# A change to a kernel

A Trainium2 kernel in raw Bass. Each change is traced through the code before it is run; then its result is given, and at the end why.

## The inputs

From the reference program:

~~~python
kernel_name = 'mk_gnn_ffn_d4_gnn_r8_9f68f3'
~~~

The reference program's inputs, by name, type and shape:

~~~text
x: float32 [2500, 256]
src: int32 [80000]
dst: int32 [80000]
L0_gnn_W_l: float32 [256, 256]
L0_gnn_W_r: float32 [256, 256]
L0_gnn_b_r: float32 [256]
L0_ffn_Wr: float32 [256, 8]
L0_ffn_br: float32 [8]
L0_ffn_W1: float32 [8, 256, 512]
L0_ffn_b1: float32 [8, 512]
L0_ffn_W2: float32 [8, 512, 256]
L0_ffn_b2: float32 [8, 256]
L0_ffn_gamma: float32 [256]
L0_ffn_beta: float32 [256]
L1_gnn_W: float32 [256, 256]
L1_gnn_b: float32 [256]
L1_gnn_gamma: float32 [256]
L1_gnn_beta: float32 [256]
L1_ffn_router_w1: float32 [256, 128]
L1_ffn_router_b1: float32 [128]
L1_ffn_router_w2: float32 [128, 6]
L1_ffn_router_b2: float32 [6]
L1_ffn_expert_w1: float32 [6, 256, 256]
L1_ffn_expert_b1: float32 [6, 256]
L1_ffn_expert_w2: float32 [6, 256, 256]
L1_ffn_expert_b2: float32 [6, 256]
L1_ffn_expert_w3: float32 [6, 256, 256]
L1_ffn_expert_b3: float32 [6, 256]
L2_gnn_W1: float32 [256, 1024]
L2_gnn_b1: float32 [1024]
L2_gnn_W2: float32 [1024, 256]
L2_gnn_b2: float32 [256]
L2_ffn_gamma: float32 [256]
L2_ffn_beta: float32 [256]
L2_ffn_Wr: float32 [256, 8]
L2_ffn_br: float32 [8]
L2_ffn_W1: float32 [8, 256, 512]
L2_ffn_b1: float32 [8, 512]
L2_ffn_W2: float32 [8, 512, 256]
L2_ffn_b2: float32 [8, 256]
L3_gnn_W: float32 [256, 64]
L3_gnn_Wl: float32 [4, 64]
L3_gnn_Wr: float32 [4, 64]
L3_gnn_b: float32 [64]
L3_ffn_Wr: float32 [256, 8]
L3_ffn_br: float32 [8]
L3_ffn_W1: float32 [8, 256, 256]
L3_ffn_b1: float32 [8, 256]
L3_ffn_g1: float32 [8, 256]
L3_ffn_be1: float32 [8, 256]
L3_ffn_m1: float32 [8, 256]
L3_ffn_v1: float32 [8, 256]
L3_ffn_W2: float32 [8, 256, 256]
L3_ffn_b2: float32 [8, 256]
L3_ffn_g2: float32 [8, 256]
L3_ffn_be2: float32 [8, 256]
L3_ffn_m2: float32 [8, 256]
L3_ffn_v2: float32 [8, 256]
L3_ffn_Wo: float32 [8, 256, 256]
L3_ffn_bo: float32 [8, 256]
~~~

## The kernel

This version passes the check below. Parts that the changes do not touch are left out, as marked.

~~~python
from contextlib import ExitStack
import concourse.bass as bass
from concourse import mybir
F32 = mybir.dt.float32
F32R = mybir.dt.float32r
F16 = mybir.dt.float16
I32 = mybir.dt.int32
ALU = mybir.AluOpType
ACT = mybir.ActivationFunctionType
AX = mybir.AxisListType
P = 128
N = 2500
D = 256
DK = D // P
NT = -(-N // P)
NP = NT * P
BLK = 512
NB = NP // BLK
TB = BLK // P
# ... lines 20 to 47 left out
class Steps:
    def __init__(self, eng, sem, base=0):
        self.eng, self.sem, self.n = eng, sem, base
    def step(self, ins):
        ins.then_inc(self.sem, 1)
        self.n = self.n + 1
    def join(self, ins):
        self.step(ins)
        self.eng.wait_ge(self.sem, self.n)
# ... lines 57 to 63 left out
    sem = nc.alloc_semaphore
# ... lines 65 to 199 left out
def stats_steps(own, dve, st, mean, var, tmp, twice):
    own.step(dve.tensor_tensor(mean, st[:, :, 1], st[:, :, 4], ALU.add))
    own.step(dve.tensor_tensor(tmp, st[:, :, 1], st[:, :, 4], ALU.subtract))
    own.join(dve.tensor_tensor(var, st[:, :, 2], st[:, :, 5], ALU.add))
    own.step(dve.tensor_scalar(mean, mean, 0.5, None, ALU.mult))
    own.step(dve.tensor_scalar(var, var, 1.0 / D, None if twice else EPS, ALU.mult, *(() if twice else (ALU.add,))))
    own.join(dve.tensor_tensor(tmp, tmp, tmp, ALU.mult))
    own.join(dve.scalar_tensor_tensor(var, tmp, 0.25, var, ALU.mult, ALU.add))
    if twice:
        own.join(dve.tensor_scalar(var, var, 1.0 + EPS, EPS * EPS, ALU.mult, ALU.add))
def prepare(nc, m, mats, all_stored, ahead):
    sem = nc.alloc_semaphore
    dve_own, root, spread, diag, copied, topped, top_turned = (
        sem(f"deg_{s}") for s in ("dve", "root", "spread", "diag", "copied", "topped", "top_turned"))
    loaded, w_turned, w_copied = (sem(f"wturn_{s}") for s in ("loaded", "turned", "copied"))
    x_turned, x_copied, ahead_in = sem("x_turned"), sem("x_copied"), sem("first_block_in")
    consts, flagged, ranked, picked, numbered, indexed, fetched, kept, stored, written = (
        sem(f"spare_{s}") for s in ("consts", "flagged", "ranked", "picked", "numbered", "indexed", "fetched",
                                    "kept", "stored", "rows_written"))
# ... lines 219 to 275 left out
            def turn_x(n):
                b, k = divmod(n, DK)
                if n >= 4:
                    pe.wait_ge(x_copied, n - 3)
                for q in range(TB):
                    mm = pe.transpose(tps[:, n % 4, q * P:(q + 1) * P], m.xn[:, b * TB + q, k * P:(k + 1) * P], m.ident[:, :])
                mm.then_inc(x_turned, 1)
# ... lines 283 to 383 left out
    sem = nc.alloc_semaphore
    built, slot_free = sem("onehots_built"), sem("onehots_used")
    x_own, want_root, root = sem("x_stats"), sem("x_var"), sem("x_root")
    high_out, rest_mm, low_out = sem("high_copied"), sem("high_taken"), sem("low_copied")
    turned, row_out = sem("counts_turned"), sem("counts_copied")
    high_stored, low_stored, row_stored = ([sem(f"{n}_stored{u}") for u in range(2)] for n in ("high", "low", "row"))
# ... lines 390 to 575 left out
def phase_norm(nc, m, name, src, out, outT=None, gamma=None, beta=None, scale=None, finish=None, kept=None, twice=False,
               ahead=None):
    sem = nc.alloc_semaphore
    dve_own, want_root, root, rooted, normed, ready = (
        sem(f"{name}_{s}") for s in ("dve", "want_root", "root", "rooted", "normed", "ready"))
# ... lines 581 to 676 left out
def phase_gather(nc, m, name, y, kind, first, row=None, w=None, w_self=None, bias=None, gamma=None, beta=None, kept=None, ahead=None, bn=None):
    sem = nc.alloc_semaphore
# ... lines 679 to 682 left out
    with (
# ... lines 684 to 698 left out
        nc.psum_tensor(f"{name}_nps", [P, DK, BLK], F32) as nps,
# ... lines 700 to 707 left out
        TURN_AT = 18 if kind == "loop" else 14
        want_root, root, off_made, scaled, ready, turned, turned_out, affine_in, stored = (
            sem(f"{name}_{n}") for n in ("want_root", "root", "off_made", "scaled", "ready", "turned", "turned_out",
                                         "affine_in", "stored"))
# ... lines 712 to 881 left out
            def stats(b, i, src):
                cut = slice(b * TB, (b + 1) * TB)
                for t in range(b * TB, (b + 1) * TB):
                    own.step(dve.bn_stats(st[:, i, t, :], src[:, t, :]))
                dve.wait_ge(own.sem, own.n)
                mean, var, tmp = (stat[:, i, j, cut] for j in range(3))
                stats_steps(own, dve, st[:, i, cut, :], mean, var, tmp, False)
                dve.sem_inc(want_root, 1)
                dve.wait_ge(root, b * ROOTS + i + 1)
                own.join(dve.reciprocal(tmp, var))
                return mean, tmp
            def scale_x(b, i):
                for t in range(b * TB, (b + 1) * TB):
                    dve.tensor_scalar(x_out[:, t, :], m.x[:, t, :], stat[:, i, 0, t:t + 1], stat[:, i, 2, t:t + 1],
                                      ALU.subtract, ALU.mult).then_inc(ready, 1)
# ... lines 897 to 948 left out
def softmax_steps(own, dve, exp, lg, top, tmp, T, EX):
    def wide(a):
        return a.unsqueeze(2).to_broadcast([P, T, EX])
    own.join(dve.tensor_reduce(top, lg, AX.X, ALU.max))
    own.join(dve.tensor_tensor(lg, lg, wide(top), ALU.subtract))
    exp()
    own.join(dve.tensor_reduce(tmp, lg, AX.X, ALU.add))
    own.join(dve.reciprocal(tmp, tmp))
    own.join(dve.tensor_tensor(lg, lg, wide(tmp), ALU.mult))
# ... lines 958 to 983 left out
def weight_views(m, widths):
    flat, at, views = m.xn[:, :, :].rearrange("p t d -> p (t d)"), 0, []
    for w_in, w_out in zip([D] + widths, widths + [D]):
        size = 2 * (w_in // P) * w_out
        views.append(flat[:, at:at + size].rearrange("p (u k n) -> p u k n", u=2, k=w_in // P))
        at += size
    return views
def phase_routed(nc, m, name, kind, EX, wr, br, widths, mats, biases, bout, func, RB, held, wr1=None, br1=None):
    sem = nc.alloc_semaphore
    r = Mem()
    r.EX, r.RB, r.held, r.func, r.mats = EX, RB, held, func, mats
    r.NH = NH = len(widths)
    NL = NH + 1
    r.outs = outs = widths + [D]
# ... lines 998 to 1006 left out
    loaded, dve_own, want_exp, exped, logits, pe_hid, act_hid, consts = (
        sem(f"{name}_{s}") for s in ("loaded", "dve", "want_exp", "exped", "logits", "pe_hid", "act_hid", "consts"))
# ... lines 1009 to 1013 left out
    r.w_in = [[sem(f"{name}_w{i}_in{u}") for u in range(2)] for i in range(NL)]
    KR = 1 if kind == "mlp" else DK
# ... lines 1016 to 1021 left out
    with ExitStack() as ctx:
        sb = lambda n, shape, dt=F32: ctx.enter_context(nc.sbuf_tensor(f"{name}_{n}", shape, dt))
# ... lines 1024 to 1028 left out
        with ExitStack() as wctx:
# ... lines 1030 to 1033 left out
            with ExitStack() as rctx:
                rb = lambda n, shape, dt=F32: rctx.enter_context(nc.sbuf_tensor(f"{name}_{n}", shape, dt))
# ... lines 1036 to 1250 left out
def routed_blocks(nc, m, name, r, pair_w):
    sem = nc.alloc_semaphore
    EX, RT, RB, NBK, NH, FT, KT = r.EX, r.RT, r.RB, r.NBK, r.NH, r.FT, r.KT
    XB, YB = 4, 2
# ... lines 1255 to 1257 left out
    PARTS = ((0, 0), (0, 1), (1, 0))
    x_in, y_put = [sem(f"{name}_x_in{i}") for i in range(XB)], [sem(f"{name}_y_put{i}") for i in range(YB)]
    turned, x_high, x_low, y_mm, y_out = (sem(f"{name}_{s}") for s in ("turned", "x_high", "x_low", "y_mm", "y_out"))
    h_mm, h_act, h_low = ([sem(f"{name}_{s}{i}") for i in range(NH)] for s in ("h_mm", "h_act", "h_low"))
    w_high, w_low = ([sem(f"{name}_{s}{i}") for i in range(NH + 1)] for s in ("w_high", "w_low"))
# ... lines 1263 to 1276 left out
    with ExitStack() as ctx:
        sb = lambda n, shape, dt=F32: ctx.enter_context(nc.sbuf_tensor(f"{name}_{n}", shape, dt))
        x_parts = [sb(f"x_{s}", [P, 2, DK, RB], F32R) for s in ("high", "low")]
        h_parts = [[sb(f"h{i}_{s}", [P, 2, FT[i], RB], F32R) for s in ("high", "low")] for i in range(NH)]
# ... lines 1281 to 1286 left out
        x_rows, y_rows = sb("x_rows", [P, XB, RT, D]), sb("y_rows", [P, YB, RT, D])
# ... lines 1288 to 1290 left out
        y_ps = ctx.enter_context(nc.psum_tensor(f"{name}_yps", [P, 2, BLK // D, D], F32))
        with nc.Block() as block:
# ... lines 1293 to 1313 left out
            def _(pool):
# ... lines 1315 to 1326 left out
                ahead = NH + XB
# ... lines 1328 to 1335 left out
            def _(pe):
# ... lines 1337 to 1350 left out
                def layer(i, b):
                    src, low = (x_parts, x_low) if i == 0 else (h_parts[i - 1], h_low[i - 1])
# ... lines 1353 to 1410 left out
            def _(dve):
# ... lines 1412 to 1433 left out
                own = Steps(dve, own_sem)
                for b in range(HB):
# ... lines 1436 to 1443 left out
                    dve.sem_inc(summed[b], 1)
def phase_experts(nc, m, name, EX, func, widths, mats, biases, dest, picked=False, bn=None, loaded=0, dense=None, row=None):
    sem = nc.alloc_semaphore
# ... lines 1447 to 1449 left out
    NL = NH + 1
    YC, HC = TB + 1, FT[-1] + 1
    w_in = [sem(f"{name}_w_in{u}") for u in range(2)]
# ... lines 1453 to 1456 left out
    x_high, x_low = sem(f"{name}_x_high"), sem(f"{name}_x_low")
    w_high, w_low = ([sem(f"{name}_{s}{u}") for u in range(2)] for s in ("w_high", "w_low"))
    h_low = [sem(f"{name}_h{i}_low") for i in range(NH)]
    if picked:
        RX, wr, br, bout = picked
        r_loaded, r_dve, r_pe, want_exp, exped, mean_in, w_ready, w_turned, mixed, picks_made = (
            sem(f"{name}_{s}") for s in ("r_loaded", "r_dve", "r_pe", "want_exp", "exped", "mean_in", "w_ready", "w_turned",
                                         "mixed", "picks_made"))
    if dense:
        wr, br, bout = dense
# ... lines 1467 to 1472 stand in the diff
        xT_flat = m.xT[:, :, :].rearrange("p k n -> p (k n)")
        w_sb, h_sb, h_at = weight_views(m, widths), [], 0
        o_flat = m.o[:, :, :].rearrange("p t d -> p (t d)")
        h_home = o_flat if dense else xT_flat
# ... lines 1477 to 1481 left out
        x_parts = [sb(f"x_{s}", [P, DK, NP], F32R) for s in ("high", "low")]
        w_parts = [[sb(f"w{i}_{s}", [P, 2, KT[i], outs[i]], F32R) for s in ("high", "low")] for i in range(NL)]
        h_parts = [[sb(f"h{i}_{s}", [P, 2, FT[i], BLK], F32R) for s in ("high", "low")] for i in range(NH)]
        PARTS = ((0, 0), (0, 1), (1, 0))
        if picked:
            r = Mem()
            wr_sb, br_sb = sb("wr", [P, DK, RX]), sb("br", [P, RX])
            lg, wd, mean = sb("lg", [P, 1, RX]), sb("wd", [P, 1, RX]), sb("mean", [P, DK])
            spare = m.xn[:, :, :].rearrange("p t d -> p (t d)")[:, NT * D - 1024:]
            bo_sb, mean_w, w_row = spare[:, 0:D], spare[:, D:2 * D].rearrange("p (k n) -> p k n", k=DK), spare[:, 2 * D:2 * D + P]
            r.m1, r.i1, r.m2, r.i2, r.d, r.w1, r.w2, r.tmp = (
                sb(n, [P, 1])[:, :] for n in ("m1", "i1", "m2", "i2", "d", "rw1", "rw2", "tmp"))
            r.hot1, r.hot2, r.rest = (sb(n, [P, 1, RX])[:, :, :] for n in ("hot1", "hot2", "rest"))
# ... lines 1495 to 1500 stand in the diff
            return min(BLK, N - b * BLK)
        h_ps = [ctx.enter_context(nc.psum_tensor(f"{name}_hps{i}", [P, FT[i], BLK], F32)) for i in range(NH)]
# ... lines 1503 to 1511 stand in the diff
                e = e2 * 2 + u
                if picked:
                    e = eng.value_load(m.picks[0:1, u:u + 1], min_val=0, max_val=RX - 1)
                if not isinstance(e2, int) or e2:
                    eng.wait_ge(y_mm, (e - 1) * (NB * TB) + YC)
                if isinstance(e2, int) and not picked and u < loaded:
                    eng.sem_inc(w_in[u], 16 * NL)
                else:
                    for i in range(NL):
                        eng.dma_start(w_sb[i][:, u, :, :], mats[i](e)).then_inc(w_in[u], 16)
                if bn is None:
                    for i in range(NH):
                        eng.dma_start(b_sb[i][:, u, 0, :], biases[i](e), allow_slow_non_contiguous=True).then_inc(b_in[u], 16)
                else:
                    for i in range(NH):
                        eng.dma_start(b_sb[i][:, u, :, :], bn[i][:, :, ds(e * FT[i], FT[i])]).then_inc(b_in[u], 16)
        first_low = 1
        def low_weights(eng, e2, u, lo, hi=NL):
            eng.wait_ge(w_high[u], e2 * NL + hi)
            for i in range(lo, hi):
                eng.tensor_tensor(w_parts[i][1][:, u, :, :], w_sb[i][:, u, :, :], w_parts[i][0][:, u, :, :].bitcast(F32),
                                  ALU.subtract).then_inc(w_low[u], 1)
        @block.sync
        def _(sp):
            if picked:
                sp.dma_start(wr_sb[:, :, :], rows(wr)).then_inc(r_loaded, 16)
# ... lines 1538 to 1547 stand in the diff
                sp.dma_start(bo_sb[0:EX, :], bout).then_inc(bo_in, 16)
            if pairs > 1:
                with sp.Fori(1, pairs) as e2:
# ... lines 1551 to 1557 stand in the diff
                for b in range(NB):
                    xv = m.x[:, b * TB:(b + 1) * TB, :]
                    pool.tensor_tensor(xv, xv, row_sb[:, :].unsqueeze(1).to_broadcast([P, TB, D]), ALU.add)
            if pairs > 1:
                with pool.Fori(1, pairs) as e2:
                    for u in range(2):
                        low_weights(pool, e2, u, 0)
        @block.tensor
        def _(pe):
            def layer0(e2, v):
# ... lines 1568 to 1574 stand in the diff
                    pe.wait_ge(h_act[0], n * FT[0] + (f + 1))
                    for k in range(DK):
                        for j, (w, x) in enumerate(PARTS):
                            mm = pe.matmul(h_ps[0][:, f, 0:width(b)], w_parts[0][w][:, u, k, f * P:(f + 1) * P],
                                           x_parts[x][:, k, b * BLK:b * BLK + width(b)],
                                           start=(k == 0 and j == 0), stop=(k == DK - 1 and j == 2))
                    mm.then_inc(h_mm[0], 1)
# ... lines 1582 to 1587 stand in the diff
                    for k in range(FT[0]):
                        for j, (w, h) in enumerate(PARTS):
                            mm = pe.matmul(h_ps[1][:, f, 0:width(b)], w_parts[1][w][:, u, k, f * P:(f + 1) * P],
                                           h_parts[0][h][:, v % 2, k, 0:width(b)],
                                           start=(k == 0 and j == 0), stop=(k == FT[0] - 1 and j == 2))
                    mm.then_inc(h_mm[1], 1)
# ... lines 1594 to 1607 stand in the diff
                        for j, (h, w) in enumerate(PARTS):
                            mm = pe.matmul(y_ps[0:tokens, q, 0:D], h_parts[-1][h][:, v % 2, k, q * P:q * P + tokens],
# ... lines 1610 to 1624 stand in the diff
                mm.then_inc(wt_made, 1)
            def mix_biases(v):
                lo, hi = mixed_tiles(v)
                pe.wait_ge(w_turned, (hi - 1) // TB + 1)
                pe.wait_ge(bo_in, 16)
                for i in range(hi - lo):
                    mm = pe.matmul(y_ps[:, i, D:2 * D], wT[:, lo + i, :], bo_sb[0:EX, :], start=True, stop=True)
                mm.then_inc(mixed, 1)
            def pair(e2, more, routing=False):
                for v in range(per_pair):
                    if NH == 2:
# ... lines 1636 to 1641 stand in the diff
                        mix_biases(v)
                    if v + 1 < per_pair:
# ... lines 1644 to 1651 stand in the diff
                pe.wait_ge(r_loaded, 48)
                pe.wait_ge(mean_in, 1)
                for k in range(DK):
                    mm = pe.matmul(logits, mean_w[:, k, :], wr_sb[:, k, :], start=(k == 0), stop=(k == DK - 1))
                mm.then_inc(r_pe, 1)
                pe.wait_ge(w_ready, 1)
                pe.transpose(y_ps[0:RX, 1, D:D + P], wd[:, 0, :], m.ident[:, :]).then_inc(r_pe, 1)
                pe.wait_ge(w_turned, 1)
                pe.matmul(mix, w_row[0:RX, :], bo_sb[0:RX, :], start=True, stop=True).then_inc(mixed, 1)
# ... lines 1661 to 1666 stand in the diff
                    pair(0, True, True)
                with pe.Fori(1 if dense else 0, pairs - 1) as e2:
# ... lines 1669 to 1671 left out
        def _(act):
            for i in range(NH):
                act.sem_inc(h_act[i], FT[i])
            def hidden(i, e2, v):
# ... lines 1676 to 1683 left out
                for f in range(FT[i]):
                    act.wait_ge(h_mm[i], n * FT[i] + (f + 1 + (HC if i else 0)))
                    bias = b_sb[i][:, u, 0, f:f + 1]
                    scale = 1.0 if bn is None else b_sb[i][:, u, 1, f:f + 1]
                    act.wait_ge(h_low[i], n * FT[i] + (f + 1))
                    w = width(b)
                    act.activation(h_sb[i][:, f, 0:w], h_ps[i][:, f, 0:w], func, bias=bias, scale=scale)
                    act.activation(h_parts[i][0][:, v % 2, f, 0:w], h_ps[i][:, f, 0:w], func, bias=bias,
                                   scale=scale).then_inc(h_act[i], 1)
            def high_weights(e2, u):
                act.wait_ge(w_in[u], (e2 + 1) * (16 * NL))
                for i in range(NL):
# ... lines 1696 to 1701 stand in the diff
                act.activation(wT[:, b * TB:(b + 1) * TB, :].rearrange("p (a i) n -> p a (i n)", a=2),
                               y_ps[0:EX, 2:4, D:2 * D], ACT.Copy).then_inc(w_turned, 1)
            def pair(e2, more, routing=False):
# ... lines 1705 to 1719 stand in the diff
                        high_weights(e2 + 1, 0)
            if picked:
                act.activation(x_parts[0][:, 1, 0:N], m.xT[:, 1, 0:N], ACT.Copy, accum_out=mean[:, 1:2]).then_inc(x_high, 1)
                act.activation(x_parts[0][:, 0, 0:N], m.xT[:, 0, 0:N], ACT.Copy).then_inc(x_high, 1)
                for i, ap in enumerate((lg[:, :, :], lg[:, :, :], r.d)):
                    act.wait_ge(want_exp, i + 1)
# ... lines 1726 to 1740 stand in the diff
                with act.Fori(1 if dense else 0, pairs - 1) as e2:
                    pair(e2, True)
            pair(pairs - 1, False)
        @block.vector
        def _(dve):
            if not picked:
                dve.sem_inc(y_add, TB)
            for i in range(NH):
                dve.sem_inc(h_low[i], FT[i])
            own = Steps(dve, sem(f"{name}_dve"))
            if picked:
                r_own = Steps(dve, r_dve)
                asked = [0]
                def exp():
                    dve.sem_inc(want_exp, 1)
                    asked[0] += 1
                    dve.wait_ge(exped, asked[0])
                L, no = lg[:, :, :], m.expert_no[:, 0:1, 0:RX]
                r_own.join(dve.tensor_reduce(mean[:, 0:1], m.xT[:, 0, 0:N], AX.X, ALU.add))
                dve.wait_ge(x_high, 1)
                r_own.join(dve.tensor_scalar(mean[:, :], mean[:, :], 1.0 / N, None, ALU.mult))
                dve.tensor_copy(mean_w[:, :, :], mean[:, :].unsqueeze(2).to_broadcast([P, DK, P])).then_inc(mean_in, 1)
                dve.wait_ge(r_loaded, 48)
# ... lines 1764 to 1775 left out
                dve.sem_inc(picks_made, 1)
                top2_weights(r_own, dve, exp, r)
                r_own.step(dve.tensor_tensor(r.hot1, r.hot1, r.w1.unsqueeze(2).to_broadcast([P, 1, RX]), ALU.mult))
                r_own.step(dve.tensor_copy(m.pair_w[:, 0:1], r.w1))
                r_own.step(dve.tensor_copy(m.pair_w[:, 1:2], r.w2))
                r_own.join(dve.tensor_tensor(r.hot2, r.hot2, r.w2.unsqueeze(2).to_broadcast([P, 1, RX]), ALU.mult))
                dve.tensor_tensor(wd[:, :, :], r.hot1, r.hot2, ALU.add).then_inc(w_ready, 1)
                dve.wait_ge(x_high, 2)
            def x_rest(b):
# ... lines 1785 to 1811 stand in the diff
                d = dest[:, lo:hi, :]
                dve.tensor_tensor(d, y_ps[:, 0:hi - lo, D:2 * D], d, ALU.add).then_inc(added, 1)
                dve.wait_ge(added, v - MIX_AT[0] + 1)
            if picked:
                low_weights(dve, 0, 0, 0, first_low)
# ... lines 1817 to 1820 left out
                dve.sem_inc(y_add, TB)
            def low(i, e2, v):
                n = e2 * per_pair + v
                for f in range(FT[i]):
                    dve.wait_ge(h_act[i], (n + 1) * FT[i] + (f + 1))
                    w = width(v % NB)
                    dve.tensor_tensor(h_parts[i][1][:, v % 2, f, 0:w], h_sb[i][:, f, 0:w],
                                      h_parts[i][0][:, v % 2, f, 0:w].bitcast(F32), ALU.subtract).then_inc(h_low[i], 1)
            def pair(e2, more, routing=False):
                for v in range(per_pair):
                    u, b = v // NB, v % NB
                    n = e2 * per_pair + v
                    if routing and v in MIX_AT:
# ... lines 1834 to 1845 stand in the diff
                        tokens = min(P, width(b) - q * P)
                        if picked:
                            w = m.pair_w[0:tokens, u:u + 1]
                        elif dense:
                            w = m.wd[0:tokens, t, ds(e2 * 2 + u, 1)]
                        else:
                            w = m.ones[0:tokens, 0:1]
# ... lines 1853 to 1864 stand in the diff
    IT = H // GRP * NB
    QN = NT // 4
    RING, ARING, PARTS = 13, 4, 4
    first = N - (NT - 1) * P
    CAP = EXP_TOP - 3.0
    sem = nc.alloc_semaphore
    w_in, xl_mm, xl_out, el_mm, el_out, el_kept, xl_done, own_sem, consts = (
        sem(f"att_{n}") for n in ("w_in", "xl_mm", "xl_out", "el_mm", "el_out", "el_kept", "xl_done", "dve", "consts"))
    peaks, peaks_turned, peak_diag, peak_mm, picked, placed, spare_mm, ask, told = (
        sem(f"att_{n}") for n in ("peaks", "peaks_turned", "peak_diag", "peak_mm", "picked", "placed", "spare_mm", "ask",
                                  "told"))
    weighted, high_done, low_done = sem("att_weighted"), sem("att_high"), sem("att_low")
    masked, used, plain_a, used_plain, evicted, acc_read, fin_done, exp_done, tail = (
        sem(f"att_{n}") for n in ("masked", "mask_used", "plain_a", "plain_used", "evicted", "acc_read", "fin",
# ... lines 1879 to 1884 stand in the diff
            return ctx.enter_context(nc.sbuf_tensor(f"att_{n}", shape, dt))
        w_sb = sb("w", [P, DK, DO])
# ... lines 1887 to 1894 left out
        S = sb("masked", [P, RING, BLK], F32R)
        o, fin, neg = sb("o", [P, TB, GRP, DA]), sb("fin", [P, TB, GRP, DO]), sb("neg", [P, TB, GRP, DO])
        rs = sb("rs", [P, 2, TB, GRP])
        ps = ctx.enter_context(nc.psum_tensor("att_ps", [P, 8, BLK], F32))
# ... lines 1899 to 1906 left out
        at = NT * (2 * DA + H + DA)
# ... lines 1908 to 1920 left out
        with nc.Block() as block:
# ... lines 1922 to 1997 left out
            def _(dve):
# ... lines 1999 to 2024 left out
                top = ps[:, 1, 0:H]
# ... lines 2026 to 2042 left out
                def low(i):
# ... lines 2044 to 2053 left out
        with nc.Block() as block:
# ... lines 2055 to 2066 left out
            def _(dve):
# ... lines 2068 to 2079 left out
                def finish(it):
                    g, c = it // NB, it % NB
                    v = sums[:, it % 2, :, :, :]
                    pos = v[:, :, 1:GRP + 1, :]
                    every = v[:, :, 0, :].rearrange("p q (h w) -> p q h w", h=GRP)
                    sf = s_f[:, c * TB:(c + 1) * TB, g * GRP:(g + 1) * GRP]
                    ov = o[:, :, :, :]
                    dve.wait_ge(evicted, it * (GRP + 1) + GRP + 1)
                    own.join(dve.tensor_tensor(ov, pos[:, :, :, 0:DA], pos[:, :, :, DA:2 * DA], ALU.add))
                    yield
                    own.join(dve.tensor_tensor(ov, ov, pos[:, :, :, 2 * DA:3 * DA], ALU.subtract))
                    yield
                    own.join(dve.tensor_tensor(ov, ov, pos[:, :, :, 3 * DA:4 * DA], ALU.subtract))
                    yield
                    own.join(dve.tensor_tensor(ov, ov, every[:, :, :, 0:DA], ALU.add))
                    yield
                    own.join(dve.tensor_tensor(ov, ov, every[:, :, :, DA:2 * DA], ALU.add))
                    dve.sem_inc(acc_read, 1)
                    yield
                    own.join(dve.tensor_tensor(rs[:, 0, :, :], o[:, :, :, DO], sf, ALU.mult))
                    yield
                    own.join(dve.tensor_scalar(rs[:, 0, :, :], rs[:, 0, :, :], 1e-12, None, ALU.max))
                    yield
                    own.join(dve.reciprocal(rs[:, 1, :, :], rs[:, 0, :, :]))
                    yield
                    dve.tensor_tensor(rs[:, 1, :, :], rs[:, 1, :, :], sf, ALU.mult).then_inc(rs_made, 1)
                    yield
                    yield
                    dve.wait_ge(fin_scaled, (it + 1) * TB * GRP)
                    flat = fin[:, :, :, :].rearrange("p q h d -> p (q h) d")
                    dve.tensor_tensor(flat, flat, bias[:, :].unsqueeze(1).to_broadcast([P, TB * GRP, DO]),
                                      ALU.add).then_inc(fin_done, 1)
                    yield
                    xv = m.x[:, c * TB:(c + 1) * TB, g * GRP * DO:(g + 1) * GRP * DO]
                    by_row = lambda w: w[:, :, :, :].rearrange("p q h d -> p q (h d)")
                    dve.wait_ge(exp_done, it + 1)
                    own.join(dve.scalar_tensor_tensor(xv, by_row(neg), 1.0, xv, ALU.min, ALU.add))
                    yield
                    own.join(dve.scalar_tensor_tensor(xv, by_row(fin), 0.0, xv, ALU.max, ALU.add))
                for it in range(IT):
                    steps = finish(it - 1) if it else iter(())
                    for u in range(1, GRP + 1):
                        for t in range(NT):
                            mask(it, u, t)
                            if (u - 1) * NT + t >= 8 and t % 2:
# ... lines 2125 to 2132 stand in the diff
                    n = it * (GRP + 1) + u
                    if u == 0:
# ... lines 2135 to 2137 left out
                    else:
                        act.wait_ge(used, it * GRP * NT + u * NT)
                    banks = ps[:, n % 2 * TB:(n % 2 + 1) * TB, :]
                    if u == 0:
                        act.activation(sums[:, it % 2, :, u, :], banks[:, :, 0:PW], ACT.Copy).then_inc(evicted, 1)
                        return
                    h = it // NB * GRP + u - 1
                    for q in range(TB):
                        t = it % NB * TB + q
                        act.activation(sums[:, it % 2, q, u, 0:2 * DA], banks[:, q, 0:2 * DA], ACT.Copy,
                                       scale=s_g[:, t, h:h + 1])
                    act.activation(sums[:, it % 2, :, u, 2 * DA:PW], banks[:, :, 2 * DA:PW], ACT.Copy).then_inc(evicted, 1)
                def exps(it):
                    act.wait_ge(rs_made, it + 1)
                    for q in range(TB):
                        for u in range(GRP):
                            act.activation(fin[:, q, u, :], o[:, q, u, 0:DO], ACT.Copy,
                                           scale=rs[:, 1, q, u:u + 1]).then_inc(fin_scaled, 1)
                    act.wait_ge(fin_done, it + 1)
                    act.activation(neg[:, :, :, :], fin[:, :, :, :], ACT.Exp).then_inc(exp_done, 1)
                for it in range(IT):
                    for t in range(NT):
# ... lines 2160 to 2163 left out
                        act.activation(plain[:, n % ARING, :], A[:, t, :], ACT.Copy).then_inc(plain_a, 1)
# ... lines 2165 to 2168 left out
                        exps(it - 1)
                    for u in range(1, GRP):
# ... lines 2171 to 2176 stand in the diff
                    n = it * (GRP + 1) + u
                    if n >= 2 and t == 0:
# ... lines 2179 to 2203 left out
def phase_store(nc, m, out):
    stored = nc.alloc_semaphore("stored")
# ... lines 2206 to 2212 left out
def program(nc, i, out, upto=99):
# ... lines 2214 to 2217 left out
    with ExitStack() as ctx:
        def sb(name, shape, dt=F32):
            return ctx.enter_context(nc.sbuf_tensor(name, shape, dt))
        m.x = sb("x_tok", [P, NT, D])
        m.xT = sb("x_feat", [P, DK, NP])
        m.ident, m.ones = sb("ident", [P, P]), sb("ones", [P, P])
# ... lines 2224 to 2229 left out
        m.deg_part = sb("deg_part", [P, NT, NT // 4])
        m.has_low = sb("has_low", [1, 1], I32)
        m.deg, m.inv_count, m.dinv_loop, m.dinv = (sb(n, [P, NT]) for n in ("deg", "inv_count", "dinv_loop", "dinv"))
# ... lines 2233 to 2238 stand in the diff
        def token_tiles(name):
            tiles = ctx.enter_context(ExitStack())
            m.xn, m.o = (tiles.enter_context(nc.sbuf_tensor(f"{name}_tok", [P, NT, D], F32)) for name in (f"{name}xn", f"{name}o"))
            return tiles
        turned = ctx.enter_context(ExitStack())
        m.wl, m.wr, m.wg = (turned.enter_context(nc.sbuf_tensor(n, [P, DK, D], F32)) for n in ("wl_t", "wr_t", "wg_t"))
# ... lines 2245 to 2268 left out
        mats3 = expert_mats(i["L3_ffn_W1"], i["L3_ffn_W2"], i["L3_ffn_Wo"])
# ... lines 2270 to 2273 left out
        phases = [
# ... lines 2275 to 2277 left out
            lambda: phase_experts(nc, m, "e0", 2, ACT.Gelu, [FH], expert_mats(i["L0_ffn_W1"], i["L0_ffn_W2"]),
                                  expert_bias(i["L0_ffn_b1"]), m.o,
                                  picked=(8, i["L0_ffn_Wr"], i["L0_ffn_br"], i["L0_ffn_b2"]), row=i["L0_ffn_beta"]),
# ... lines 2281 to 2289 left out
            lambda: phase_gather(nc, m, "g2", m.xn, "keep", first, i["L2_gnn_b2"],
                                 ahead=lambda: [(v[:, u, :, :], w(u)) for v, w in zip(weight_views(m, [FH]), mats2) for u in range(2)],
                                 bn=(vectors, constants)),
            lambda: phase_experts(nc, m, "e2", 2, ACT.Gelu, [FH],
                                  mats2, [lambda e: per_partition(i["L2_gnn_b1"][e * FH:(e + 1) * FH])], m.x, loaded=2),
            lambda: phase_norm(nc, m, "n8", m.x, m.o, m.xT, gamma=i["L2_ffn_gamma"], beta=i["L2_ffn_beta"], kept=m.xn_rows,
                               twice=True),
            lambda: without_tiles("e3", phase_routed, "e3", "top", 8, i["L2_ffn_Wr"], i["L2_ffn_br"], [FH],
# ... lines 2298 to 2307 stand in the diff
            if phase is drop_turned:
                phase()
# ... lines 2310 to 2313 left out
def kernel(**inputs):
# ... lines 2315 to 2320 left out
    for name, value in inputs.items():
        a = _np.ascontiguousarray(value)
        arrays[f"in_{name}"] = a
        views[name] = nc.dram_tensor(f"in_{name}", a.shape, _mybir.dt.from_np(a.dtype), kind="ExternalInput").ap()
# ... lines 2325 to 2328 left out
~~~

## The check

Each version is built for the chip and then run in the instruction-level simulator with its race detector on. The run must end, and the outputs must be finite and agree with the reference within bounds. A version can fail by a data race, a semaphore race, a deadlock, NaN or inf, wrong values, a read of memory that it has not written, or a refusal by the build. The simulator fills memory that was never written with NaN and refuses most reads of bytes that still belong to an earlier tile. The race detector takes semaphore waits and drains, with what follows from them, as order. Queue order serves between TensorE's matmuls and transposes, except in the row-tile case below; on another engine it does not order a compute instruction's write after an earlier compute instruction's read, whatever the distance. It also counts as data races, when nothing orders them, two engines on one PSUM bank and 32-partition quadrant, reads included; two matmuls from different row tiles of one tiling mode into one bank and quadrant; and two Pool instructions in which different Q7 cores both read or both write the same 16 partitions, the cores being counted from each operand's start partition. A wait on an engine's compute instruction covers its earlier compute instructions. Most reads of SBUF or PSUM bytes last written under another tensor's name are refused, padding included.

## Change 1, to the kernel above

~~~diff
--- before.py
+++ after.py
@@ -1467,6 +1467,9 @@
         r_loaded, r_dve, logits_made, want_exp, exped, w_ready, wt_made, w_turned, mixed, added, bo_in, logits_read = (
             sem(f"{name}_{s}") for s in ("r_loaded", "r_dve", "logits", "want_exp", "exped", "w_ready", "wt_made", "w_turned",
                                          "mixed", "added", "bo_in", "logits_read"))
+        x_scaled, x_turned, x_dve, wr_high, wr_low = (
+            sem(f"{name}_{s}") for s in ("x_scaled", "x_turned", "x_dve", "wr_high", "wr_low"))
+        want_root, root = sem(f"{name}_want_root"), sem(f"{name}_root")
     with ExitStack() as ctx:
         sb = lambda n, shape, dt=F32: ctx.enter_context(nc.sbuf_tensor(f"{name}_{n}", shape, dt))
         outs = widths + [D]
@@ -1495,6 +1498,10 @@
         if dense:
             wr_sb, br_sb, bo_sb = sb("wr", [P, DK, EX]), sb("br", [P, EX]), sb("bo", [P, D])
             lg, top, tmp = sb("lg", [P, NT, EX]), sb("top", [P, NT]), sb("tmp", [P, NT])
+            wr_parts = [sb(f"wr_{s}", [P, DK, EX], F32R) for s in ("high", "low")]
+            used = sum(2 * (w_in // P) * w_out for w_in, w_out in zip([D] + widths, outs))
+            x_rows = m.xn[:, :, :].rearrange("p t d -> p (t d)")[:, used:used + 2 * TB * D].rearrange("p (b q d) -> p b q d", b=2, q=TB)
+            ROUTED = ((0, 2 * TB, TB - 1), (2 * TB, NT, 1))
             wT = o_flat[0:EX, NP:2 * NP].rearrange("p (t n) -> p t n", t=NT)
         row_sb, row_in = sb("row", [P, D]) if row is not None else None, sem(f"{name}_row_in")
         def width(b):
@@ -1503,9 +1510,14 @@
         y_ps = ctx.enter_context(nc.psum_tensor(f"{name}_yps", [P, TB, BLK], F32))
         block = ctx.enter_context(nc.Block())
         per_pair = 2 * NB
-        TURN_AT, MIX_AT = range(1, NB + 1), range(2, 9)
+        TURN_AT, MIX_AT = range(1, NB + 1), range(3, per_pair)
         def mixed_tiles(v):
-            return (2 * (v - 2), 2 * (v - 1)) if v <= NB else (8 + 4 * (v - 6), 12 + 4 * (v - 6))
+            return (2 * (v - 3), 2 * (v - 2)) if v <= NB else (6 + 4 * (v - 6), min(NT, 10 + 4 * (v - 6)))
+        def turned_x(b):
+            at = 2 if b == 1 else 0
+            return y_ps[:, at:at + DK, :]
+        def x_part(i, b):
+            return x_parts[i][:, :, b * BLK:(b + 1) * BLK]
         pairs = EX // 2
         def load_pair(eng, e2):
             for u in range(2):
@@ -1538,10 +1550,10 @@
                 sp.dma_start(br_sb[:, :], br.partition_broadcast(P)).then_inc(r_loaded, 16)
                 sp.dma_start(bo_sb[0:RX, :], bout).then_inc(r_loaded, 16)
                 sp.wait_ge(picks_made, 1)
+            load_pair(sp, 0)
             if dense:
                 sp.dma_start(wr_sb[:, :, :], rows(wr)).then_inc(r_loaded, 16)
                 sp.dma_start(br_sb[:, :], br.partition_broadcast(P)).then_inc(r_loaded, 16)
-            load_pair(sp, 0)
             if row is not None:
                 sp.dma_start(row_sb[:, :], row.partition_broadcast(P)).then_inc(row_in, 16)
             if dense:
@@ -1551,7 +1563,8 @@
                     load_pair(sp, e2)
         @block.gpsimd
         def _(pool):
-            low_weights(pool, 0, 0, first_low)
+            if not dense:
+                low_weights(pool, 0, 0, first_low)
             low_weights(pool, 0, 1, 0)
             if row is not None:
                 pool.wait_ge(row_in, 16)
@@ -1568,7 +1581,7 @@
                 u, b = v // NB, v % NB
                 n = e2 * per_pair + v
                 if b == 0:
-                    pe.wait_ge(w_low[u], (e2 + 1) * NL)
+                    pe.wait_ge(w_low[u], e2 * NL + (1 if dense else NL))
                 if u == 0:
                     pe.wait_ge(x_low, b + 1)
                 for f in range(FT[0]):
@@ -1582,6 +1595,8 @@
             def layer1(e2, v):
                 u, b = v // NB, v % NB
                 n = e2 * per_pair + v
+                if dense and b == 0:
+                    pe.wait_ge(w_low[u], e2 * NL + 2)
                 pe.wait_ge(h_low[0], (n + 2) * FT[0])
                 for f in range(FT[1]):
                     pe.wait_ge(h_act[1], n * FT[1] + (f + 1))
@@ -1594,14 +1609,18 @@
             def last(e2, v, routing=False):
                 u, b = v // NB, v % NB
                 n = e2 * per_pair + v
+                if dense and b == 0:
+                    pe.wait_ge(w_low[u], e2 * NL + NL)
                 pe.wait_ge(h_low[-1], (n + 2) * FT[-1])
+                if routing and v + 2 < NB:
+                    pe.wait_ge(x_low, v + 3)
                 for q in range(TB):
                     if routing and v in MIX_AT and q == 0:
                         pe.wait_ge(added, v - MIX_AT[0] + 1)
                     if routing and v in TURN_AT and q == 2:
                         pe.wait_ge(w_turned, v)
-                    if routing and v == 0 and q == TB - 1:
-                        pe.wait_ge(logits_read, 1)
+                    if routing and v in (0, 2) and q == ROUTED[v // 2][2]:
+                        pe.wait_ge(logits_read, v // 2 + 1)
                     tokens = min(P, width(b) - q * P)
                     pe.wait_ge(y_add, n * TB + (q + 1))
                     for k in range(FT[-1]):
@@ -1610,15 +1629,26 @@
                                            w_parts[-1][w][:, u, k, :],
                                            start=(k == 0 and j == 0), stop=(k == FT[-1] - 1 and j == 2))
                     mm.then_inc(y_mm, 1)
-            def logits():
-                pe.wait_ge(r_loaded, 32)
-                for t in range(NT):
+            def logits(i):
+                lo, hi, q = ROUTED[i]
+                pe.wait_ge(wr_low, 1)
+                pe.wait_ge(x_low, -(-hi // TB))
+                for t in range(lo, hi):
                     for k in range(DK):
-                        mm = pe.matmul(y_ps[:, TB - 1, D + t * EX:D + (t + 1) * EX], m.xT[:, k, t * P:(t + 1) * P],
-                                       wr_sb[:, k, :], start=(k == 0), stop=(k == DK - 1))
+                        for j, (w, x) in enumerate(PARTS):
+                            mm = pe.matmul(y_ps[:, q, D + (t - lo) * EX:D + (t - lo + 1) * EX],
+                                           x_parts[x][:, k, t * P:(t + 1) * P], wr_parts[w][:, k, :],
+                                           start=(k == 0 and j == 0), stop=(k == DK - 1 and j == 2))
                 mm.then_inc(logits_made, 1)
+            def turn_x(b):
+                pe.wait_ge(x_scaled, b + 1)
+                out = turned_x(b)
+                for q in range(TB):
+                    for k in range(DK):
+                        mm = pe.transpose(out[:, k, q * P:(q + 1) * P], x_rows[:, b % 2, q, k * P:(k + 1) * P], m.ident[:, :])
+                mm.then_inc(x_turned, 1)
             def turn_weights(b):
-                pe.wait_ge(w_ready, 1)
+                pe.wait_ge(w_ready, 1 if b < 2 else 2)
                 for q in range(TB):
                     mm = pe.transpose(y_ps[0:EX, 2 + q // 2, D + q % 2 * P:D + (q % 2 + 1) * P], m.wd[:, b * TB + q, 0:EX],
                                       m.ident[:, :])
@@ -1636,6 +1666,8 @@
                         layer1(e2, v)
                     if routing and v:
                         pe.wait_ge(y_add, v * TB + TB)
+                    if routing and v + 2 < NB:
+                        turn_x(v + 2)
                     if routing and v in TURN_AT:
                         turn_weights(v - 1)
                     if routing and v in MIX_AT:
@@ -1644,8 +1676,8 @@
                         layer0(e2, v + 1)
                     elif more:
                         layer0(e2 + 1, 0)
-                    if routing and v == 0:
-                        logits()
+                    if routing and v in (0, 2):
+                        logits(v // 2)
                     last(e2, v, routing)
             if picked:
                 logits, mix = y_ps[:, 0, D:D + RX], y_ps[:, 2, D:2 * D]
@@ -1661,6 +1693,9 @@
             pe.sem_inc(y_mm, YC)
             if NH == 2:
                 pe.sem_inc(h_mm[1], HC)
+            if dense:
+                turn_x(0)
+                turn_x(1)
             layer0(0, 0)
             if pairs > 1:
                 if dense:
@@ -1696,6 +1731,10 @@
                     act.activation(w_parts[i][0][:, u, :, :], w_sb[i][:, u, :, :], ACT.Copy).then_inc(w_high[u], 1)
             def high_x(b):
                 cut = slice(b * BLK, (b + 1) * BLK)
+                if dense:
+                    act.wait_ge(x_turned, b + 1)
+                    act.activation(x_part(0, b), turned_x(b), ACT.Copy).then_inc(x_high, 1)
+                    return
                 act.activation(x_parts[0][:, :, cut], m.xT[:, :, cut], ACT.Copy).then_inc(x_high, 1)
             def turned_weights(b):
                 act.wait_ge(wt_made, b + 1)
@@ -1705,15 +1744,18 @@
                 for v in range(per_pair):
                     if NH == 2:
                         hidden(1, e2, v)
+                    if routing and v + 2 < NB:
+                        high_x(v + 2)
                     if routing and v in TURN_AT:
                         turned_weights(v - 1)
                     if v + 1 < per_pair:
                         hidden(0, e2, v + 1)
                     elif more:
                         hidden(0, e2 + 1, 0)
-                    if routing and v == 0:
-                        act.wait_ge(want_exp, 1)
-                        act.activation(lg[:, :, :], lg[:, :, :], ACT.Exp).then_inc(exped, 1)
+                    if routing and v in (0, 2):
+                        lo, hi, _q = ROUTED[v // 2]
+                        act.wait_ge(want_exp, v // 2 + 1)
+                        act.activation(lg[:, lo:hi, :], lg[:, lo:hi, :], ACT.Exp).then_inc(exped, 1)
                     if v == 1:
                         high_weights(e2, 1)
                     elif v == NB + 1 and more:
@@ -1726,15 +1768,23 @@
                     act.activation(ap, ap, ACT.Exp).then_inc(exped, 1)
                 act.wait_ge(r_pe, 2)
                 act.activation(w_row[0:RX, :], y_ps[0:RX, 1, D:D + P], ACT.Copy).then_inc(w_turned, 1)
-            if not picked:
+            if dense:
+                high_x(0)
+                high_x(1)
+            elif not picked:
                 high_x(0)
             high_weights(0, 0)
-            if not picked:
+            if dense:
+                act.wait_ge(r_loaded, 32)
+                act.activation(wr_parts[0][:, :, :], wr_sb[:, :, :], ACT.Copy).then_inc(wr_high, 1)
+            elif not picked:
                 for b in range(1, NB):
                     high_x(b)
             if not dense:
                 act.wait_ge(x_low, NB)
             hidden(0, 0, 0)
+            if dense:
+                tail_root(act, m, want_root, root, NT - TB, NT)
             if pairs > 1:
                 if dense:
                     pair(0, True, True)
@@ -1785,27 +1835,57 @@
                 cut = slice(b * BLK, b * BLK + (width(b) if picked else BLK))
                 if not picked:
                     dve.wait_ge(x_high, b + 1)
+                if dense:
+                    dve.tensor_tensor(x_part(1, b), turned_x(b), x_part(0, b).bitcast(F32), ALU.subtract).then_inc(x_low, 1)
+                    return
                 dve.tensor_tensor(x_parts[1][:, :, cut], m.xT[:, :, cut], x_parts[0][:, :, cut].bitcast(F32),
                                   ALU.subtract).then_inc(x_low, 1)
-            if not picked:
+            def scale_x(b):
+                if b >= 2:
+                    dve.wait_ge(x_turned, b - 1)
+                for q in range(TB):
+                    t = b * TB + q
+                    ins = dve.tensor_scalar(x_rows[:, b % 2, q, :], m.x[:, t, :], m.tail_stat[:, 0, t:t + 1],
+                                            m.tail_stat[:, 3, t:t + 1], ALU.subtract, ALU.mult)
+                ins.then_inc(x_scaled, 1)
+            def last_stats():
+                x_own = Steps(dve, x_dve)
+                for t in range(NT - TB, NT):
+                    x_own.step(dve.bn_stats(m.tail_st[:, t, :], m.x[:, t, :]))
+                dve.wait_ge(x_dve, x_own.n)
+                tail_norm(x_own, dve, m, want_root, root, NT - TB, NT)
+            if dense:
+                scale_x(0)
+                scale_x(1)
                 x_rest(0)
-                low_weights(dve, 0, 0, 0, first_low)
-            for b in range(0 if picked else 1, NB):
-                x_rest(b)
-            def route():
-                L = lg[:, :, :]
-                r_own = Steps(dve, r_dve)
+                x_rest(1)
+                for i in range(NL):
+                    low_weights(dve, 0, 0, i, i + 1)
+                scale_x(2)
+                dve.wait_ge(wr_high, 1)
+                dve.tensor_tensor(wr_parts[1][:, :, :], wr_sb[:, :, :], wr_parts[0][:, :, :].bitcast(F32),
+                                  ALU.subtract).then_inc(wr_low, 1)
+            else:
+                if not picked:
+                    x_rest(0)
+                    low_weights(dve, 0, 0, 0, first_low)
+                for b in range(0 if picked else 1, NB):
+                    x_rest(b)
+            r_own = Steps(dve, r_dve) if dense else None
+            def route(i):
+                lo, hi, q = ROUTED[i]
+                L, T = lg[:, lo:hi, :], hi - lo
                 def exp():
                     dve.sem_inc(want_exp, 1)
-                    dve.wait_ge(exped, 1)
+                    dve.wait_ge(exped, i + 1)
                 dve.wait_ge(r_loaded, 32)
-                dve.wait_ge(logits_made, 1)
-                dve.tensor_tensor(L, y_ps[:, TB - 1, D:D + NT * EX].rearrange("p (t e) -> p t e", e=EX),
-                                  br_sb[:, :].unsqueeze(1).to_broadcast([P, NT, EX]), ALU.add).then_inc(logits_read, 1)
-                dve.wait_ge(logits_read, 1)
-                softmax_steps(r_own, dve, exp, L, top[:, :], tmp[:, :], NT, EX)
-                dve.tensor_copy(m.wd[:, :, :], L).then_inc(w_ready, 1)
-                dve.wait_ge(w_ready, 1)
+                dve.wait_ge(logits_made, i + 1)
+                dve.tensor_tensor(L, y_ps[:, q, D:D + T * EX].rearrange("p (t e) -> p t e", e=EX),
+                                  br_sb[:, :].unsqueeze(1).to_broadcast([P, T, EX]), ALU.add).then_inc(logits_read, 1)
+                dve.wait_ge(logits_read, i + 1)
+                softmax_steps(r_own, dve, exp, L, top[:, lo:hi], tmp[:, lo:hi], T, EX)
+                dve.tensor_copy(m.wd[:, lo:hi, :], L).then_inc(w_ready, 1)
+                dve.wait_ge(w_ready, i + 1)
             def add_biases(v):
                 lo, hi = mixed_tiles(v)
                 dve.wait_ge(mixed, v - MIX_AT[0] + 1)
@@ -1834,12 +1914,16 @@
                         add_biases(v)
                     if NH == 2:
                         low(1, e2, v)
+                    if routing and v + 2 < NB:
+                        x_rest(v + 2)
+                        if v + 3 < NB:
+                            scale_x(v + 3)
                     if v + 1 < per_pair:
                         low(0, e2, v + 1)
                     elif more:
                         low(0, e2 + 1, 0)
-                    if routing and v == 0:
-                        route()
+                    if routing and v in (0, 2):
+                        route(v // 2)
                     for q in range(TB):
                         t = b * TB + q
                         dve.wait_ge(y_mm, n * TB + (q + 1 + YC))
@@ -1853,12 +1937,24 @@
                         dve.scalar_tensor_tensor(dest[0:tokens, t, :], y_ps[0:tokens, q, 0:D], w, dest[0:tokens, t, :], ALU.mult,
                                                  ALU.add).then_inc(y_add, 1)
             low(0, 0, 0)
+            if dense:
+                last_stats()
             if pairs > 1:
                 if dense:
                     pair(0, True, True)
                 with dve.Fori(1 if dense else 0, pairs - 1) as e2:
                     pair(e2, True)
             pair(pairs - 1, False)
+def tail_norm(own, dve, m, want_root, root, lo, hi):
+    mean, var, tmp, scale = (m.tail_stat[:, i, lo:hi] for i in range(4))
+    stats_steps(own, dve, m.tail_st[:, lo:hi, :], mean, var, tmp, False)
+    dve.sem_inc(want_root, 1)
+    dve.wait_ge(root, 1)
+    own.join(dve.reciprocal(scale, var))
+def tail_root(act, m, want_root, root, lo, hi):
+    var = m.tail_stat[:, 1, lo:hi]
+    act.wait_ge(want_root, 1)
+    act.activation(var, var, ACT.Sqrt).then_inc(root, 1)
 def phase_attention(nc, m, W, Wl, Wr, b):
     H = HEADS
     GRP = 2
@@ -1879,6 +1975,7 @@
                                   "exp", "tail"))
     a_in = [sem(f"att_a_in{i}") for i in range(4)]
     rs_made, fin_scaled = sem("att_rs_made"), sem("att_fin_scaled")
+    want_root, root = sem("att_want_root"), sem("att_root")
     el_in = [sem(f"att_el_in{i}") for i in range(2)]
     with ExitStack() as ctx:
         def sb(n, shape, dt=F32):
@@ -2125,8 +2222,17 @@
                                 next(steps, None)
                     for _s in steps:
                         pass
-                for _s in finish(IT - 1):
-                    pass
+                def stats(lo, hi):
+                    for t in range(lo, hi):
+                        own.step(dve.bn_stats(m.tail_st[:, t, :], m.x[:, t, :]))
+                EARLY = (NB - 1) * TB
+                stats(0, 9)
+                for i, _s in enumerate(finish(IT - 1)):
+                    if i == 9:
+                        stats(9, EARLY)
+                    if i == 11:
+                        dve.wait_ge(own.sem, own.n)
+                        tail_norm(own, dve, m, want_root, root, 0, EARLY)
             @block.scalar
             def _(act):
                 def evict(it, u):
@@ -2171,6 +2277,7 @@
                         evict(it, u)
                 evict(IT - 1, GRP)
                 exps(IT - 1)
+                tail_root(act, m, want_root, root, 0, (NB - 1) * TB)
             @block.tensor
             def _(pe):
                 def product(it, u, t):
@@ -2233,6 +2340,7 @@
         m.dinv_row = sb("dinv_row", [P, NP])
         m.edge_col = m.dinv_row[:, 0:2 * NCOLP].bitcast(F16).rearrange("p (i c d) -> p i c d", i=2, d=2)
         m.wd = sb("route_w", [P, NT, 8])
+        m.tail_st, m.tail_stat = m.wd[:, :, 0:6], m.deg_part[:, :, 0:4].rearrange("p t j -> p j t")
         m.pair_w = sb("pair_w", [P, 2])
         m.spare_col = sb("spare_col", [P, NT])
         m.picks = sb("picks", [1, 2], I32)
@@ -2298,10 +2406,9 @@
                                   [i["L2_ffn_W1"], i["L2_ffn_W2"]], [i["L2_ffn_b1"]], i["L2_ffn_b2"], ACT.Gelu, BLK // 2, True),
             lambda: phase_norm(nc, m, "n9", m.x, m.xn, m.xT),
             lambda: without_tiles("a3", phase_attention, i["L3_gnn_W"], i["L3_gnn_Wl"], i["L3_gnn_Wr"], i["L3_gnn_b"]),
-            lambda: phase_norm(nc, m, "n10", m.x, m.o, m.xT, ahead=[(v[:, 0, :, :], w(0)) for v, w in zip(weight_views(m, [256, 256]), mats3)]),
             lambda: phase_experts(nc, m, "e4", 8, ACT.Relu, [256, 256],
                                   mats3,
-                                  [i["L3_ffn_b1"], i["L3_ffn_b2"]], m.x, loaded=1, dense=(i["L3_ffn_Wr"], i["L3_ffn_br"], i["L3_ffn_bo"]),
+                                  [i["L3_ffn_b1"], i["L3_ffn_b2"]], m.x, dense=(i["L3_ffn_Wr"], i["L3_ffn_br"], i["L3_ffn_bo"]),
                                   bn=constants),
         ]
         for phase in phases[:upto]:
~~~

### Trace

1. Hunks in diff order.
- New semaphores for dense: x_scaled, x_turned, x_dve, wr_high, wr_low, want_root, root.
- `wr_parts` (2 × 64 B), `x_rows` inside `m.xn`, and ROUTED.
- MIX_AT and mixed_tiles shift; `turned_x` views `y_ps` banks 0-1 (b=1: banks 2-3).
- SP issues load_pair before the router loads. Pool drops the low parts of u=0 when dense.
- PE: finer w_low waits, turn_x, two logits parts, moved logits_read waits.
- ACT: high_x from PSUM, wr_high, two exps, tail_root.
- DVE: scale_x, last_stats, w_low for u=0, route(i), and `r_own` at outer level.
- Attention: early bn_stats, tail_norm, tail_root.
- `tail_st` in `m.wd`, `tail_stat` in `deg_part`; n10 is removed and loaded=1 dropped.

2. Sizes: NT=20, NB=5, TB=4, NL=3, FT=[2,2], per_pair=10. `used` = 3·(2·2·256) = 3072. `x_rows` takes 2048 more, ending at 5120 = NT·D, so it fits exactly and clears the weight views. The two h_sb views need at most 2·1024 = 2048 columns of `m.o`, below wT's start at 2560. `y_ps` has one 2 KiB bank per q, and h_ps takes 4 banks, 8 in all. SBUF grows by 128 B.

3. n10 is gone, so who writes what it wrote? xT is no longer read in the printed dense paths: x_part comes from turned_x and logits use x_parts. Weights: loaded=0 makes load_pair DMA both u, adding 48 to each w_in, which high_weights awaits. `x_rows` is filled by four tensor_scalar per block before x_scaled. No read of unwritten xn or o bytes appears.

4. Attention statistics. Are tiles 0-15 of m.x final at `stats(0, 9)`? finish(IT-2) is c=3 of the last group, drained in `for _s in steps`, and ends in own.join. finish(IT-1) writes only tiles 16-19. Its yields: index 8 after rs_made, 9 the bare one, 10 fin_done, 11 after the ALU.min join. At 11, tail_norm signals want_root. ACT has finished exps(IT-1), needed by that min, and reaches tail_root, so DVE's root wait ends. stats_steps closes with join before sem_inc, so ACT's Sqrt sees var.

5. The aliases: deg_part is [P,20,5], so columns 0:4 exist; bn_stats' six values fit wd's eight. In e4, last_stats writes tail_st 16-19 and joins its readers before route(1) overwrites wd[8:20]. Other uses of deg_part are left out. scale_x(0..3) use attention's statistics, across the block end; scale_x(4) runs at v=1, after last_stats.

6. m.x is also dest. Does a y write hit a tile before it is normalised? Tiles 0-3 are written at v=0, scaled in the preamble; tiles 16-19 are scaled at v=1 and first written at v=4. The read-to-write order runs x_scaled → turn_x → x_turned → high_x → x_high, which DVE awaits in x_rest(b).

7. Preamble progress. DVE scale_x(0), scale_x(1); PE turn_x(0), turn_x(1); ACT high_x(0), high_x(1); DVE x_rest(0), x_rest(1). ACT high_weights gives w_high[0]=3, and DVE makes w_low 1, 2, 3. scale_x(2) needs x_turned≥1, which protects x_rows[0]. ACT awaits r_loaded 32, then wr_high; DVE then gives wr_low. layer0(0,0) needs w_low≥1 and x_low≥1. hidden(0,0,0), low(0,0,0), then last_stats with ACT's tail_root. No cycle.

8. PSUM at v=0. turn_x(2) rewrites banks 0-1; x_low≥1 was awaited by layer0(0,0), and x_rest(0) had awaited x_high 1, covering ACT's read. logits(0) writes bank 3, columns 256-319, after x_low≥2, so turned_x(1) has been read. last(0,0) awaits x_low≥3 before touching banks 0-1, and logits_read≥1 before q=3. DVE does x_rest(2) before route(0) and neither needs last(0,0), so it proceeds.

9. v=1: y_add≥8 (initial 4 plus 4) precedes turn_x(3). turn_weights(0) writes banks 2-3 with w_ready 1; wd tiles 0-7 are done. last(0,1) awaits x_low≥4, and w_turned 1 at q=2. ACT reads 2-3 while DVE reads 0-1. v=2: turn_x(4), turn_weights(1), logits(1) after x_low≥5 into bank 1 (96 columns), and last waits logits_read 2 at q=1. route(1) on DVE follows x_rest(4), and ACT's second exp follows hidden(0,0,3). It drains.

10. Biases: v=3,4,5 give (0,2),(2,4),(4,6); 6..9 give (6,10),(10,14),(14,18),(18,20). All 20 tiles appear once. Two-tile mixes use banks 0-1 while turn_weights(2..4) uses 2-3; four-tile mixes begin after turning ends. w_turned demands are 1,1,2,3,4,5,5, all reachable. turn_weights(2) awaits w_ready 2. add_biases reads dest after PE's y_add wait and `mixed`, so DVE's earlier dest writes are ordered. last waits `added` before q=0.

11. w_low[0] now has DVE then Pool incrementing. Can Pool's meet a wait meant for DVE's? Pool's e2=1 part awaits w_high[0]≥6, issued by ACT after v=6, whose hidden(0,0,7) follows PE's last(0,0) and its w_low≥3. The increments are separated. For u=1 Pool makes layers in order, and each layer's first use waits 1, 2 or 3 past e2·3.

12. `r_own = Steps(dve, r_dve) if dense else None` resets picked's r_own. Its printed picked uses stand earlier; four left-out lines near the first y_add cannot be judged.

13. Operand rules: high_x and x_rest read F32 PSUM over two banks, with one PSUM input on DVE. The Trainium skill's PSUM page allows VectorE at most one PSUM tensor input and one bank per matmul; both hold. Pool touches no PSUM. The three-part logits keep the precision of the split operands.

14. The riskiest access is turn_x(v+2) into banks 0-1 among y outputs and logits. It is closed by `pe.wait_ge(y_add, v * TB + TB)` before and, after, by `pe.wait_ge(x_low, v + 3)` for the y outputs and by x_low≥5 in logits(1) for the logits. No fault follows from the printed lines, so a pass is forecast; the remaining doubt lies in left-out uses of deg_part and r_own.

Verdict before the run: it passes the check (chance of passing: 82 in 100).

### Result

The version passed the check. It also gave the right result on a Trainium2 chip.

## Why change 1 passed

A near version failed with a data race:

~~~text
PsumBankConflict: PSUM bank conflict (core 0): Activation READ(e4_yps) and the earlier PE WRITE(e4_yps) both use PSUM bank 4, partitions 0-31, and nothing orders them: the earlier instruction is PE instruction #10285 and engine Activation is only synchronized with PE instructions through #10283.
Prior Instruction I-31281 :  PE Matmult out=[dt.float32@e4_yps_set+384:[[2048, 128], [1, 128]]] in=[dt.float32@ident_set:[[128, 128], [1, 128]], dt.float32@a3xn_tok_set+4224:[[5120, 128], [1, 128]]] start_tensor_calc=True stop_tensor_calc=True is_transpose=True tile_size=(128, 128) tile_position=(0, 0) 
[cut]
~~~

From that version to this one:

~~~diff
--- before.py
+++ after.py
@@ -1515,8 +1515,8 @@
             return (2 * (v - 3), 2 * (v - 2)) if v <= NB else (6 + 4 * (v - 6), min(NT, 10 + 4 * (v - 6)))
         def turned_x(b):
-            at = D if b == 1 else 0
-            return y_ps[:, :, at:at + D].rearrange("p q (k n) -> p q k n", k=DK)
+            at = 2 if b == 1 else 0
+            return y_ps[:, at:at + DK, :]
         def x_part(i, b):
-            return x_parts[i][:, :, b * BLK:(b + 1) * BLK].rearrange("p k (q n) -> p q k n", q=TB)
+            return x_parts[i][:, :, b * BLK:(b + 1) * BLK]
         pairs = EX // 2
         def load_pair(eng, e2):
@@ -1646,5 +1646,5 @@
                 for q in range(TB):
                     for k in range(DK):
-                        mm = pe.transpose(out[:, q, k, :], x_rows[:, b % 2, q, k * P:(k + 1) * P], m.ident[:, :])
+                        mm = pe.transpose(out[:, k, q * P:(q + 1) * P], x_rows[:, b % 2, q, k * P:(k + 1) * P], m.ident[:, :])
                 mm.then_inc(x_turned, 1)
             def turn_weights(b):
~~~

The riskiest place is the preamble, where PE turns block 1 while ACT still copies block 0 out of `y_ps`. PE runs `turn_x(0)` and `turn_x(1)` with no wait on ACT between them; ACT's `high_x(0)` waits only for `x_turned` 1. What keeps this right is `at = 2 if b == 1 else 0` with `y_ps[:, at:at + DK, :]`: block 0 lies in `y_ps` banks 0-1 and block 1 in 2-3, so the overlapping accesses are in different banks. DVE's `x_rest(0)` likewise stays clear of ACT's `high_x(1)`.

The near version used `at = D if b == 1 else 0` over all four banks, so both blocks shared every bank, in different columns. The message's PE write, at `e4_yps_set+384`, is D + 128 within the first bank; its source `+4224` is 3072 + 1024 + 128. That is `turn_x(1)`, q=0, k=1. That makes #10285 the second transpose of `turn_x(1)`, so #10283, through which ACT is synchronized, is the last of `turn_x(0)`, which raises `x_turned` to 1. The read is therefore `high_x(0)`, since `high_x(1)` waits for 2.

The rule is by bank and 32-partition quadrant, whatever the columns: the message applies it, and the Trainium skill's PSUM page gives it as a hardware error, reads included.

The trace in hindsight. Step 1 recorded the deciding fact ("b=1: banks 2-3"), but step 7 ran `turn_x(1)` beside `high_x(0)` and tested for a cycle and for the reuse of `x_rows`, never for shared banks. So the nearest hazard was not closed explicitly.

Step 14 is false in part: "closed by `pe.wait_ge(y_add, v * TB + TB)` before". That wait is under `if routing and v`, so for `turn_x(2)` at v=0 it is skipped; `layer0(0, 0)`'s `x_low` 1 protects it, as step 8 says. The recounted sizes, tiles and semaphore values hold.

The pass settles, for this run, the doubts about left-out uses of `deg_part` and `r_own`; step 2's `h_sb` placement also rested on left-out lines.

To carry over. When a PSUM buffer is filled in turns by PE and drained by ACT or DVE, check that blocks in flight together lie in different banks, since disjoint columns of one bank still collide.
